# A change to a kernel

A Trainium2 kernel in raw Bass. Each change is traced through the code before it is run; then its result is given, and at the end why.

## The inputs

The reference program's inputs, by name, type and shape:

~~~text
L0_attn_a_x_in: float32 [8, 512, 128]
L0_attn_a_W_in: float32 [128, 256]
L0_attn_a_W_x: float32 [128, 160]
L0_attn_a_W_dt: float32 [128, 128]
L0_attn_a_b_dt: float32 [128]
L0_attn_a_A_log: float32 [128, 16]
L0_attn_a_D_param: float32 [128]
L0_attn_a_W_out: float32 [128, 128]
L0_attn_a_ln_g: float32 [128]
L0_attn_a_ln_b: float32 [128]
L0_attn_b_Wq: float32 [128, 128]
L0_attn_b_Wk: float32 [128, 128]
L0_attn_b_Wv: float32 [128, 128]
L0_attn_b_Wo: float32 [128, 128]
L0_attn_b_bo: float32 [128]
L0_ffn_w_gate: float32 [352, 128]
L0_ffn_w_up: float32 [352, 128]
L0_ffn_w_down: float32 [128, 352]
L1_attn_a_Wq: float32 [128, 1024]
L1_attn_a_Wk: float32 [128, 1024]
L1_attn_a_Wv: float32 [128, 1024]
L1_attn_a_Wo: float32 [1024, 128]
L1_attn_a_Wf: float32 [128, 16]
L1_attn_a_bf: float32 [16]
L1_attn_a_Wg: float32 [128, 1024]
L1_attn_a_qnw: float32 [1024]
L1_attn_a_knw: float32 [1024]
L1_attn_a_onw: float32 [64]
L1_attn_a_kconv_w: float32 [1024, 4]
L1_attn_a_vconv_w: float32 [1024, 4]
L1_attn_b_qkv_w: float32 [384, 128]
L1_attn_b_qkv_b: float32 [384]
L1_attn_b_out_w: float32 [128, 128]
L1_attn_b_out_b: float32 [128]
L1_ffn_weight: float32 [128, 128]
~~~

## The kernel

This version passes the check below. Parts that the changes do not touch are left out, as marked.

~~~python
from collections import namedtuple
from contextlib import ExitStack
import concourse.bass as bass
from concourse import mybir
F32 = mybir.dt.float32
BF16 = mybir.dt.bfloat16
I32 = mybir.dt.int32
ALU = mybir.AluOpType
ACT = mybir.ActivationFunctionType
AX_X = mybir.AxisListType.X
P = 128
D = 128
B = 8
T = 512
NT = T // P
N_STATE = 16
FF = 352
FQ = 16
FB = FF // FQ
KF = 3
HEADS_A = 16
DH_A = 64
GA = HEADS_A // 2
TAPS = 4
WIN = 2
# ... lines 26 to 30 left out
LATE = 2
# ... lines 32 to 59 left out
    def sb(self, name, shape, dt=F32):
        return self.stack.enter_context(self.nc.sbuf_tensor(f"{self.name}_{name}", shape, dt))
    def ps(self, name, shape, dt=F32):
        return self.stack.enter_context(self.nc.psum_tensor(f"{self.name}_ps_{name}", shape, dt))
    def sems(self, names):
        found = {n: self.nc.alloc_semaphore(f"{self.name}_{n}") for n in names.split()}
        self.used += found.values()
        return named(**found)
# ... lines 68 to 78 left out
def pipeline_pairs(engine, step, number=B):
# ... lines 80 to 187 left out
        scale = st.sb("scale", [P, nblk])
# ... lines 189 to 278 left out
def ssm_stages(nc, w, X, XN):
    with Stage(nc, "ssm") as outer:
# ... lines 281 to 401 left out
        with Stage(nc, "scan") as st:
            PAIRS = N_STATE // 2
# ... lines 404 to 520 left out
        with Stage(nc, "ln_ssm") as st:
# ... lines 522 to 527 left out
            with st.block() as block:
# ... lines 529 to 551 left out
                def _(dve):
# ... lines 553 to 559 left out
                    def scale(n):
# ... lines 561 to 572 left out
def ffn0_stages(nc, w, X):
    XB = P // FQ
    PAIRS = B // 2
    def widen(t, n):
        return t.rearrange("p (n o) -> p n o", o=1).broadcast_to([P, t.shape[1], n])
    with Stage(nc, "ffn") as outer:
        XQ = outer.sb("xq", [P, B, T])
        with Stage(nc, "fx") as st:
            TOK = 2 * NT
            NB = TOK * XB
            RING = 3
# ... lines 584 to 586 left out
            ssq, var, lnv, rough, v1, v2, rstd = (st.sb(n, [P, PAIRS, TOK]) for n in ("ssq", "var", "lnv", "rough", "v1", "v2", "rstd"))
# ... lines 588 to 590 left out
            with st.block() as block:
                @block.tensor
                def _(pe):
                    def center(g):
                        k, before = g % PAIRS, g - RING
# ... lines 596 to 600 left out
                        for t in range(TOK):
                            n, at = 2 * k + t // NT, t % NT * P
# ... lines 603 to 707 left out
        with Stage(nc, "fh") as st:
# ... lines 709 to 720 left out
            def real(j):
                return 0 <= j < G
            with st.block() as block:
                @block.tensor
                def _(pe):
# ... lines 726 to 733 left out
                    def turn(j):
                        pe.wait_ge(s.hq, j + 1)
                        pe.wait_ge(s.ht, 2 * j)
                        for c in range(KF):
                            cols = min(P, FF - c * P)
# ... lines 739 to 762 left out
                def _(act):
                    def gated(j):
# ... lines 765 to 921 left out
def norm_ffn1_stage(nc, w, X, out=None):
    HALF = B // 2
    with Stage(nc, "sf") as st:
# ... lines 925 to 932 left out
        with st.block() as block:
# ... lines 934 to 994 left out
            def _(dve):
# ... lines 996 to 1002 left out
                def scale(n):
# ... lines 1004 to 1029 left out
def forgetting_attention_stages(nc, w, X, XN):
    ncum_rows = nc.dram_tensor("ncum_rows", (P, KF, T), BF16, kind="Internal").ap()
    with Stage(nc, "fa") as outer:
        loaded, stored = outer.sems("loaded stored")
        held = named(
            wp=outer.sb("wp", [P, GA, 4, P]), wo=outer.sb("wo", [P, GA, P]), vec=outer.sb("vec", [P, GA, 3 + 2 * TAPS]), nc=outer.sb("nc", [P, KF, T], BF16), cr=[outer.sb(f"cr{k}", [P, T], BF16) for k in range(3)], mhl=outer.sb("mhl", [P, NT, 2, DH_A], BF16),
# ... lines 1036 to 1039 left out
def forget_gates(nc, w, XN, ncum_rows, held):
    with Stage(nc, "fg") as st:
        fps = st.ps("f", [P, T])
        ab, e, ln, mn, ng, cum, r1, r2, ones = (st.sb(n, [P, T]) for n in ("ab", "e", "ln", "mn", "ng", "cum", "r1", "r2", "ones"))
        NC, CR, MHL = held.nc, held.cr, held.mhl
        s = st.sems("ones zero made f ab e ln mn ng cum hi r1 mid r2 lo put")
        with st.block() as block:
# ... lines 1047 to 1072 left out
            def _(dve):
# ... lines 1074 to 1081 left out
                dve.memset(MHL[:, :, :, 0:3], 1.0).then_inc(s.made, 1)
# ... lines 1083 to 1087 left out
                dve.tensor_tensor(ng[:, :], ln[:, :], mn[:, :], ALU.subtract).then_inc(s.ng, 1)
                dve.wait_ge(s.ng, 1)
                dve.tensor_tensor_scan(cum[:, :], ones[:, :], ng[:, :], 0.0, ALU.mult, ALU.add).then_inc(s.cum, 1)
                dve.wait_ge(s.cum, 1)
                dve.tensor_copy(NC[:, 0, :], cum[:, :]).then_inc(s.hi, 1)
                dve.wait_ge(s.hi, 1)
                dve.tensor_tensor(r1[:, :], cum[:, :], NC[:, 0, :], ALU.subtract).then_inc(s.r1, 1)
                dve.wait_ge(s.r1, 1)
                dve.tensor_copy(NC[:, 1, :], r1[:, :]).then_inc(s.mid, 1)
                dve.wait_ge(s.mid, 1)
                dve.tensor_tensor(r2[:, :], r1[:, :], NC[:, 1, :], ALU.subtract).then_inc(s.r2, 1)
                dve.wait_ge(s.r2, 1)
                dve.tensor_copy(NC[:, 2, :], r2[:, :]).then_inc(s.lo, 1)
def forget_units(nc, w, X, XN, ncum_rows, held):
# ... lines 1102 to 1108 stand in the diff
    CUT = T // FOLD
    rows_dram = nc.dram_tensor("rms_rows", (U // WIN + 4, 96, CUT), F32, kind="Internal").ap()
    roots_dram = rows_dram.rearrange("j (r s) c -> j r (s c)", s=FOLD)
    def real(u):
        return 0 <= u < U
    def seen(u, each=1):
        return each * min(max(u, 0), U)
    def windows(i):
        q, o = i // WIN + 3, i // WIN - 1
        return (q if 0 <= q < U // WIN else None), (o if 0 <= o < U // WIN else None)
    def folded(j):
        return 32 * (min(j, U // WIN) + max(j - 4, 0))
    def rows_of(q, o):
        return slice(0 if q is not None else 64, 96 if o is not None else 64)
    with Stage(nc, "fu") as st:
        wp, wo, vec = held.wp, held.wo, held.vec
        qw, ow = st.sb("qw", [P, GA]), st.sb("ow", [P, GA])
        KV = st.sb("kv", [P, 2, T])
        VS = [st.sb(f"vs{k}", [P, T]) for k in range(2)]
        K = [st.sb(f"ks{k}", [P, T]) for k in range(KR)]
# ... lines 1129 to 1141 stand in the diff
        SG = st.sb("sg", [P, T])
        OG = [st.sb(f"og{k}", [P, T]) for k in range(2)]
        MS = st.sb("ms", [96, T])
        VAR, ROOT, STEP1, STEP2 = (st.sb(n, [96, CUT]) for n in ("var", "root", "step1", "step2"))
# ... lines 1146 to 1164 stand in the diff
                sp.wait_ge(held.loaded, 16 * (GA + 2))
                sp.wait_ge(held.stored, 16)
                for i in range(-AHEAD, U + OUT + 2):
                    u = i + 2
                    if real(u):
                        n, g = divmod(u, GA)
                        sp.wait_ge(s.sc, seen(u - 2, 3))
                        for h in range(2):
                            row = HEADS_A * n + 2 * g + h
                            sp.dma_start(CR[u % 3][64 * h:64 * h + KF, :], ncum_rows[row, :, :]).then_inc(crs[u % 3], 16)
                        sp.wait_ge(s.put, 16 * (u // WIN + 1))
                        sp.wait_ge(s.qn, u)
                        sp.wait_ge(s.kn, u)
                        for j in range(2):
                            for h in range(2):
                                row = ROWS * j + 2 * (u % WIN) + h
                                sp.dma_start(RB[head(h), j, :], roots_dram[u // WIN, row:row + 1, :].broadcast_to([64, T])).then_inc(s.rb, 16)
                    if i % WIN == 1 and windows(i - 3) != (None, None):
                        j, r = (i - 3) // WIN + 3, rows_of(*windows(i - 3))
                        sp.wait_ge(s.r, j + 1)
                        sp.wait_ge(s.put, 16 * j)
                        sp.dma_start(rows_dram[j, r, :], R[j % 2][r, :]).then_inc(s.put, 16)
# ... lines 1187 to 1193 left out
                    if i % WIN == 1 and windows(i - 1) != (None, None):
# ... lines 1195 to 1198 left out
                        for g in range(3):
                            if g < 2 and r.start == 0:
                                sp.dma_start(VAR[32 * g:32 * g + 32, :], MS[32 * g:32 * g + ROWS, :]).then_inc(s.fold, 16)
                            elif g == 2 and r.stop == 96:
                                for h in range(2):
                                    sp.dma_start(VAR[64 + 16 * h:80 + 16 * h, :], MS[64 + ROWS * h:64 + ROWS * h + WIN, :]).then_inc(s.fold, 16)
                for k in range(3):
                    sp.wait_ge(crs[k], 32 * len(range(k, U, 3)))
                sp.wait_ge(s.rb, 64 * U)
                sp.wait_ge(s.ro, 32 * U)
            @block.tensor
            def _(pe):
                def scores(b, blocks):
                    k, q, cr = KN[b % 3], QN[b % 3], CR[b % 3]
                    for t, at in blocks:
                        for h in range(2):
                            pe.matmul(sps[:, h, at:at + T - t * P], k[head(h), t * P:(t + 1) * P], q[head(h), t * P:T], start=(at == 0), stop=False)
                    pe.wait_ge(s.rr, b + 1)
                    for t, at in blocks:
                        for h in range(2):
                            pe.matmul(sps[:, h, at:at + T - t * P], cr[head(h), t * P:(t + 1) * P], RR[head(h), t * P:T], start=False, stop=False)
                    for t, at in blocks:
                        for j in range(2):
                            for h in range(2):
                                m = pe.matmul(sps[:, h, at:at + P], w.eye2[head(h), j, :], w.past2[head(h), j, :], start=False, stop=(j == 1 and t == blocks[-1][0]))
                    m.then_inc(s.sc, 1)
                def maximum(u, blocks):
# ... lines 1226 to 1232 stand in the diff
                    for t, at in blocks:
                        for j in range(2):
# ... lines 1235 to 1372 stand in the diff
                        act.wait_ge(s.fold, folded(q))
                        act.activation(MS[0:64, :], ssps[0:64, :], ACT.Identity, bias=w.eps_rms[0:64, 0:1]).then_inc(s.msq, 1)
                    if o is not None:
                        act.wait_ge(s.so, WIN * o + WIN)
                        act.wait_ge(s.fold, folded(o + 4))
                        for k, cols in THIRDS:
# ... lines 1379 to 1431 stand in the diff
                        dve.wait_ge(s.sc, seen(u - 2, 3))
# ... lines 1433 to 1498 stand in the diff
                pool.tensor_tensor(qw[:, :], vec[:, :, 0], vec[:, :, 1], ALU.mult).then_inc(s.set, 1)
                pool.wait_ge(s.set, 1)
                pool.tensor_scalar(qw[:, :], qw[:, :], 0.5 * DH_A ** -0.5, None, ALU.mult).then_inc(s.set, 1)
# ... lines 1502 to 1532 stand in the diff
                        pool.wait_ge(s.ya, j + 1)
                        pool.tensor_tensor(e, y, y, ALU.mult).then_inc(s.yb, 1)
                        pool.wait_ge(s.yb, j + 1)
                        pool.tensor_tensor(e, e, x, ALU.mult).then_inc(s.yc, 1)
                        pool.wait_ge(s.yc, j + 1)
# ... lines 1538 to 1547 stand in the diff
                        pool.tensor_tensor(e, e, x, ALU.mult).then_inc(s.yf, 1)
                        pool.wait_ge(s.yf, j + 1)
                        pool.tensor_scalar(f, e, 0.375, -1.25, ALU.mult, ALU.add).then_inc(s.yg, 1)
                        pool.wait_ge(s.yg, j + 1)
                        pool.tensor_tensor(f, f, e, ALU.mult).then_inc(s.yh, 1)
                        pool.wait_ge(s.yh, j + 1)
                        pool.tensor_scalar(f, f, 1.875, None, ALU.add).then_inc(s.yi, 1)
# ... lines 1555 to 1564 stand in the diff
        V = outer.sb("v", [P, B, T])
        stack = [outer.sb(f"stack{n}", [64 + ROPE_ROWS, HEADS_B // 2, T], BF16) for n in "qk"]
        parts = [outer.sb(n, [P, 2, B, T], BF16) for n in ("hi", "mid", "lo")]
        un = [outer.sb(f"un{k}", [P, 2, T]) for k in range(2)]
        first = outer.sems("first").first
        rope_project(nc, w, XN, V, parts_dram, stack, first, parts, un)
        rope_attend(nc, w, X, V, parts_dram, stack, first, parts, un)
def load_stack(sp, stack, parts_dram, n, pairs, sem):
    for r, (kp, qp) in enumerate(ROPE_ORDER):
        for j, part in ((0, qp), (1, kp)):
            src = parts_dram[part, j, :, n, :].rearrange("(p e d) t -> e d p t", e=2, d=DH_B)
# ... lines 1576 to 1578 left out
def rope_project(nc, w, XN, V, parts_dram, stack, first, parts, un):
    with Stage(nc, "rp") as st:
# ... lines 1581 to 1584 left out
        rb, rot, d1 = ([st.sb(f"{n}{k}", [P, 2, T]) for k in range(2)] for n in ("rb", "rot", "d1"))
        sq, cl, ln = (st.sb(n, [P, 2, T]) for n in ("sq", "cl", "ln"))
        s = st.sems("main comp v vc ra rb rot sq ss cl ln r un hi d1 mid lo put put0")
        def real(n):
            return 0 <= n < B
        with st.block() as block:
            @block.sync
            def _(sp):
                def put(n, sem):
# ... lines 1594 to 1688 left out
def rope_attend(nc, w, X, V, parts_dram, stack, first, parts, un):
    ROWS = ROPE_ROWS
    PAIRS = HEADS_B // 2
    GROUPS = HEADS_B // 4
    STEPS = GROUPS * NT
    U = 2 * STEPS
    LOAD = 16 * 4 * len(ROPE_ORDER)
    with Stage(nc, "rt") as st:
# ... lines 1697 to 1702 left out
        RING = 3
        sps = [st.ps(f"s{k}", [P, 2, T]) for k in range(RING)]
# ... lines 1705 to 1708 left out
        rest = [st.sb(f"rest{k}", [P, 2, T]) for k in range(LATE)]
# ... lines 1710 to 1714 left out
        with st.block() as block:
# ... lines 1716 to 1755 left out
            def _(pe):
                def scores(n, k, i):
                    q4, t = divmod(k, NT)
                    u = U * n + 2 * k + i
                    pe.wait_ge(s.exp, max(u - RING + 1, 0))
                    for e in range(2):
                        rows = slice(64 * e, 64 * e + ROWS)
                        m = pe.matmul(sps[u % RING][:, e, :], stack[1][rows, 2 * q4 + i, t * P:(t + 1) * P], stack[0][rows, 2 * q4 + i, :], start=True, stop=True)
                    m.then_inc(s.sc, 1)
                def values(n, k):
                    q4, t = divmod(k, NT)
                    pe.wait_ge(s.exp, U * n + 2 * k + 2)
                    if t == 0:
                        pe.wait_ge(s.osb, GROUPS * n + q4)
                        pe.wait_ge(s.va, NT * n + NT)
                    for j in range(4):
                        m = pe.matmul(ops[32 * j:32 * j + 32, :], va[:, t, 4 * q4 + j, :], pr[k % 2][j // 2][:, j % 2, :], start=(t == 0), stop=(t == NT - 1))
                    m.then_inc(s.pv, 1)
# ... lines 1774 to 1859 left out
def hybrid_kernel(nc, d, out, stop=99):
    Stage.opened.clear()
    with Stage(nc, "w") as st:
        X = st.sb("X", [P, B, T])
        XN = st.sb("XN", [P, B, T])
# ... lines 1865 to 1879 left out
        sems = st.sems("early loaded passed")
# ... lines 1881 to 1896 left out
        lo, hi = stop if isinstance(stop, tuple) else (0, stop)
# ... lines 1898 to 1901 left out
def constants():
# ... lines 1903 to 1908 left out
    head, low = np.arange(P) // DH_A, np.arange(P) % DH_A
# ... lines 1910 to 1940 left out
def layouts(x, i):
# ... lines 1942 to 1959 left out
    cols = [i["L1_attn_a_qnw"].reshape(GA, P, 1), i["L1_attn_a_knw"].reshape(GA, P, 1), np.broadcast_to(onw[None, :, None], (GA, P, 1)),
# ... lines 1961 to 1983 left out
~~~

## The check

Each version is built for the chip and then run in the instruction-level simulator with its race detector on. The run must end, and the outputs must be finite and agree with the reference within bounds. A version can fail by a data race, a semaphore race, a deadlock, NaN or inf, wrong values, a read of memory that it has not written, or a refusal by the build. The simulator fills memory that was never written with NaN and refuses most reads of bytes that still belong to an earlier tile.

## Change 1, to the kernel above

~~~diff
--- before.py
+++ after.py
@@ -1102,7 +1102,8 @@
     U = B * GA
     AHEAD = 4 * WIN
     OUT = WIN + 2
-    KR, VR, NR = 7, 8, 6
+    NEAR = 2
+    KR, VR, NR = 7, 3, 6
     THIRDS = ((0, slice(0, 171)), (1, slice(171, 342)), (3, slice(342, T)))
     ROWS = 2 * WIN
     FOLD = 32 // ROWS
@@ -1129,13 +1130,16 @@
         Q = [st.sb(f"qs{k}", [P, T]) for k in range(KR)]
         VT = [st.sb(f"vt{k}", [P, NT, P]) for k in range(VR)]
         NUM = [st.sb(f"num{k}", [P, T]) for k in range(NR)]
-        Q2, K2, N2 = (st.sb(n, [P, T]) for n in ("sqq", "sqk", "sqn"))
+        Q2 = [st.sb(f"sqq{k}", [P, T]) for k in range(2)]
+        K2, N2 = st.sb("sqk", [P, T]), st.sb("sqn", [P, T])
         P0 = [st.sb(f"p0{k}", [P, 2, T]) for k in range(2)]
         P13, P2 = st.sb("p13", [P, 2, T]), st.sb("p2", [P, 2, T // 2])
+        DS = st.sb("ds", [P, 2, T - P])
         RB, RO = st.sb("rb", [P, 2, T]), st.sb("ro", [P, T])
         QN = [st.sb(f"qn{k}", [P, T]) for k in range(3)]
         KN = [st.sb(f"kn{k}", [P, T]) for k in range(3)]
-        QM, KM = st.sb("qm", [P, T], BF16), st.sb("km", [P, T], BF16)
+        QM = [st.sb(f"qm{k}", [P, T], BF16) for k in range(2)]
+        KM = [st.sb(f"km{k}", [P, T], BF16) for k in range(2)]
         CR, MHL = held.cr, held.mhl
         RR = st.sb("rr", [P, T], BF16)
         nm = st.sb("nm", [P, NT, 2])
@@ -1146,19 +1150,17 @@
         R = [st.sb(f"r{k}", [96, CUT]) for k in range(2)]
         kvps, sps, mps = (st.ps(n, [P, 2, T]) for n in ("kv", "s", "m"))
         nps, ssps = st.ps("n", [P, T]), st.ps("ss", [P, T])
-        s = st.sems("set kvp tap t1 t2 cv th sk sv vt vc qp qc q2 k2 sa so dsq msq mso fold bits ya yb yc yd y1 ye yf yg yh yi r rb ro put cr0 cr1 cr2 qn kn qm km "
-                    "mx red hi ml rt rr sc ex pv d1 d2 ds n2 nc gp tg sg gated og wo x")
+        s = st.sems("set kp vp tapk tapv k1 k2 k3 v1 v2 v3 thk thv sk sv vt vc qp qc q2 kk sa so dsq msq mso fold bits ya yb yc yd y1 ye yf yg yh yi r rb ro put "
+                    "cr0 cr1 cr2 qn kn qm km mx red hi ml rt rr sc ex pv d1 d2 ds n2 nc gp tg sg gated og wo x")
         crs = (s.cr0, s.cr1, s.cr2)
         def head(h):
             return slice(64 * h, 64 * h + 64)
-        def second(a):
-            return a % 2 == 1 and a < AHEAD - 2
-        def projected(a, j):
-            return ((nps[:, :], sps[:, 1, :])[j]) if second(a) else kvps[:, j, :]
-        def taken(a):
-            return P13 if second(a) else KV
-        def emptied(a):
-            return max(a - 1, 0) if a < AHEAD - 1 else a
+        def place(a):
+            return 1 if a % 2 == 1 and a < AHEAD - NEAR else 0
+        def vacated(a):
+            return max(a - 1, 0) if a <= AHEAD - NEAR else a
+        def cleared(e):
+            return AHEAD - NEAR if e == 0 else 0
         with st.block() as block:
             @block.sync
             def _(sp):
@@ -1226,7 +1228,7 @@
                     cr = CR[u % 3]
                     for t, at in blocks:
                         for h in range(2):
-                            pe.matmul(mps[:, h, at:at + (t + 1) * P], QM[head(h), t * P:(t + 1) * P], KM[head(h), 0:(t + 1) * P], start=(at == 0), stop=False)
+                            pe.matmul(mps[:, h, at:at + (t + 1) * P], QM[u % 2][head(h), t * P:(t + 1) * P], KM[u % 2][head(h), 0:(t + 1) * P], start=(at == 0), stop=False)
                     for t, at in blocks:
                         for h in range(2):
                             pe.matmul(mps[:, h, at:at + (t + 1) * P], w.pick[head(h), :], cr[head(h), 0:(t + 1) * P], start=False, stop=False)
@@ -1235,138 +1237,154 @@
                             for h in range(2):
                                 m = pe.matmul(mps[:, h, at + t * P:at + (t + 1) * P], w.eye2[head(h), j, :], w.mask2[head(h), j, :], start=False, stop=(j == 1 and t == blocks[-1][0]))
                     m.then_inc(s.mx, 1)
-                def values(b, blocks):
-                    for t, p in blocks:
+                def values(p):
+                    for t, e in ((0, P0[p % 2]), (1, P13[:, :, 0:3 * P]), (3, P13[:, :, 3 * P:T]), (2, P2)):
                         for h in range(2):
-                            m = pe.matmul(nps[head(h), t * P:T], VT[b % VR][:, t, head(h)], p[:, h, :], start=(t == 0), stop=(t == 2))
+                            m = pe.matmul(nps[head(h), t * P:T], VT[p % VR][:, t, head(h)], e[:, h, :], start=(t == 0), stop=(t == 2))
                     m.then_inc(s.pv, 1)
+                def denominators(p, k, alone):
+                    first, rest = P0[p % 2], DS
+                    pe.matmul(ssps[96:P, 0:P], w.seld[:, 0, k, :], first[:, 0, 0:P], start=(k == 0), stop=False)
+                    pe.matmul(ssps[96:P, P:T], w.seld[:, 0, k, :], rest[:, 0, :], start=False, stop=False)
+                    pe.matmul(ssps[0:32, 0:P], w.seld[:, 1, k, :], first[:, 1, 0:P], start=(k == 0 and alone), stop=False)
+                    for q, cols in THIRDS:
+                        at = slice(max(cols.start, P), cols.stop)
+                        v = pe.matmul(ssps[32 * q:32 * q + 32, at], w.seld[:, 1, k, :], rest[:, 1, at.start - P:at.stop - P], start=(k == 0 and alone and q == 1), stop=(k == WIN - 1))
+                    v.then_inc(s.so, 1)
                 pe.wait_ge(held.loaded, 16 * (GA + 2))
-                for i in range(-AHEAD, U + OUT + 2):
-                    a, d, m, b, p, c, o = i + AHEAD, i + AHEAD - 1, i + 1, i, i - 1, i - OUT, i - OUT - 1
+                for i in range(-AHEAD, U + OUT + 3):
+                    a, d, e, f, m, b, p, c, o = i + AHEAD, i + AHEAD - 1, i + NEAR, i + NEAR - 1, i + 1, i, i - 1, i - OUT, i - OUT - 2
+                    if real(a):
+                        n, g = divmod(a, GA)
+                        pe.wait_ge(s.sk, vacated(a))
+                        pe.matmul(kvps[:, place(a), :], wp[:, g, 1, :], XN[:, n, :], start=True, stop=True).then_inc(s.kp, 1)
+                    if real(o) and o % 2:
+                        g = o % GA
+                        pe.wait_ge(s.red, seen(b + 1, 4))
+                        pe.wait_ge(s.og, o + 1)
+                        pe.matmul(mps[:, 0, :], wo[:, g - 1, :], OG[0][:, :], start=True, stop=False)
+                        pe.matmul(mps[:, 0, :], wo[:, g, :], OG[1][:, :], start=False, stop=True).then_inc(s.wo, 1)
+                    if real(a) or real(c):
+                        pe.wait_ge(s.ex, seen(b, 3))
+                    if real(c):
+                        n, g = divmod(c, GA)
+                        pe.matmul(sps[:, 1, :], wp[:, g, 3, :], XN[:, n, :], start=True, stop=True).then_inc(s.gp, 1)
+                    if real(a):
+                        n, g = divmod(a, GA)
+                        pe.wait_ge(s.q2, a)
+                        pe.matmul(sps[:, 0, :], wp[:, g, 0, :], XN[:, n, :], start=True, stop=True).then_inc(s.qp, 1)
+                    if real(b):
+                        pe.wait_ge(s.ml, b + 1)
+                        for t in range(NT):
+                            k = pe.transpose(mps[:, 1, :].bitcast(BF16)[:, t * P:(t + 1) * P], MHL[:, t, :, :].rearrange("p h c -> p (h c)"), w.identb[:, :])
+                        k.then_inc(s.rt, 1)
+                    if real(e):
+                        n, g = divmod(e, GA)
+                        pe.wait_ge(s.sk, cleared(e))
+                        pe.wait_ge(s.sv, e)
+                        pe.matmul(kvps[:, 1, :], wp[:, g, 2, :], XN[:, n, :], start=True, stop=True).then_inc(s.vp, 1)
+                    if real(f):
+                        pe.wait_ge(s.sv, f + 1)
+                        pe.wait_ge(s.vc, f)
+                        pe.wait_ge(s.nc, seen(p))
+                        for t in range(NT):
+                            k = pe.transpose(nps[:, t * P:(t + 1) * P], VS[f % 2][:, t * P:(t + 1) * P], w.ident[:, :])
+                        k.then_inc(s.vt, 1)
                     if real(b):
                         pe.wait_ge(s.qn, b + 1)
                         pe.wait_ge(s.kn, b + 1)
                         pe.wait_ge(crs[b % 3], 32 * (b // 3 + 1))
-                        pe.wait_ge(s.q2, seen(a))
-                        pe.wait_ge(s.sg, seen(c))
+                        pe.wait_ge(s.q2, seen(a + 1))
+                        pe.wait_ge(s.sg, seen(c + 1))
                         scores(b, ((0, 0),))
                     if real(m):
                         pe.wait_ge(s.qm, m + 1)
                         pe.wait_ge(s.km, m + 1)
                         pe.wait_ge(crs[m % 3], 32 * (m // 3 + 1))
-                        pe.wait_ge(s.rr, m)
-                        pe.wait_ge(s.vc, seen(d))
-                        pe.wait_ge(s.x, seen(o) // 2)
+                        pe.wait_ge(s.rr, seen(b + 1))
+                        pe.wait_ge(s.x, seen(o + 1) // 2)
                         maximum(m, ((3, 0),))
-                    if real(a):
-                        n, g = divmod(a, GA)
-                        pe.wait_ge(s.sk, emptied(a))
-                        pe.wait_ge(s.sv, emptied(a))
-                        for j in range(2):
-                            pe.matmul(projected(a, j), wp[:, g, 1 + j, :], XN[:, n, :], start=True, stop=True).then_inc(s.kvp, 1)
+                    if real(p):
+                        pe.wait_ge(s.vc, seen(f + 1))
+                        pe.wait_ge(s.ex, 3 * p + 3)
+                        pe.wait_ge(s.nc, p)
+                        values(p)
                     if real(b):
                         pe.wait_ge(s.ex, 3 * b + 1)
                         scores(b, ((1, 0), (3, 3 * P)))
                     if real(m):
                         pe.wait_ge(s.red, 4 * m + 1)
                         maximum(m, ((0, 0), (2, P)))
-                    if real(b):
-                        pe.wait_ge(s.vc, b + 1)
-                        pe.wait_ge(s.nc, b)
-                        values(b, ((0, P0[b % 2]),))
-                        pe.wait_ge(s.ex, 3 * b + 2)
-                        scores(b, ((2, 0),))
-                    if real(m):
-                        pe.wait_ge(s.red, 4 * m + 3)
-                        maximum(m, ((1, 0),))
                     k = d % WIN
                     if real(d):
                         pe.wait_ge(s.q2, d + 1)
-                        pe.wait_ge(s.k2, d + 1)
+                        pe.wait_ge(s.kk, d + 1)
                         pe.wait_ge(s.msq, d // WIN)
                     if real(p):
                         pe.wait_ge(s.n2, p + 1)
                         pe.wait_ge(s.ds, p + 1)
                         pe.wait_ge(s.mso, p // WIN)
                     if real(d):
-                        pe.matmul(ssps[0:32, :], w.selq[:, k, :], Q2[:, :], start=(k == 0), stop=(k == WIN - 1 and not real(p)))
+                        pe.matmul(ssps[0:32, :], w.selq[:, k, :], Q2[d % 2][:, :], start=(k == 0), stop=(k == WIN - 1 and not real(p)))
                         pe.matmul(ssps[32:64, :], w.selk[:, k, :], K2[:, :], start=(k == 0), stop=(k == WIN - 1 and not real(p))).then_inc(s.sa, 1)
                     if real(p):
                         pe.matmul(ssps[64:96, :], w.selo[:, k, :], N2[:, :], start=(k == 0), stop=(k == WIN - 1))
-                        pe.matmul(ssps[96:P, :], w.seld[:, 0, k, :], P0[p % 2][:, 0, :], start=(k == 0), stop=False)
-                        for q, cols in THIRDS:
-                            v = pe.matmul(ssps[32 * q:32 * q + 32, cols], w.seld[:, 1, k, :], P0[p % 2][:, 1, cols], start=(k == 0 and q < 2 and not real(d)), stop=(k == WIN - 1))
-                        v.then_inc(s.so, 1)
-                    if real(a) or real(c):
-                        pe.wait_ge(s.ex, seen(b + 1, 3))
-                    if real(a):
-                        n, g = divmod(a, GA)
-                        pe.wait_ge(s.q2, a)
-                        pe.matmul(sps[:, 0, :], wp[:, g, 0, :], XN[:, n, :], start=True, stop=True).then_inc(s.qp, 1)
-                    if real(c):
-                        n, g = divmod(c, GA)
-                        pe.wait_ge(s.sg, c)
-                        pe.matmul(sps[:, 1, :], wp[:, g, 3, :], XN[:, n, :], start=True, stop=True).then_inc(s.gp, 1)
-                    if real(d):
-                        pe.wait_ge(s.red, seen(m + 1, 4))
-                        pe.wait_ge(s.vc, d)
-                        pe.wait_ge(s.sv, d + 1)
-                        for t in range(NT):
-                            k = pe.transpose(mps[:, 1, t * P:(t + 1) * P], VS[d % 2][:, t * P:(t + 1) * P], w.ident[:, :])
-                        k.then_inc(s.vt, 1)
-                    if real(o) and o % 2:
-                        g = o % GA
-                        pe.wait_ge(s.red, seen(m + 1, 4))
-                        pe.wait_ge(s.x, o // 2)
-                        pe.wait_ge(s.og, o + 1)
-                        pe.matmul(mps[:, 0, :], wo[:, g - 1, :], OG[0][:, :], start=True, stop=False)
-                        pe.matmul(mps[:, 0, :], wo[:, g, :], OG[1][:, :], start=False, stop=True).then_inc(s.wo, 1)
+                        denominators(p, k, not real(d))
                     if real(b):
                         pe.wait_ge(s.ex, 3 * b + 2)
-                        values(b, ((1, P13[:, :, 0:3 * P]), (3, P13[:, :, 3 * P:T])))
-                        pe.wait_ge(s.ex, 3 * b + 3)
-                        values(b, ((2, P2),))
+                        scores(b, ((2, 0),))
                     if real(m):
-                        pe.wait_ge(s.vc, seen(d + 1))
-                        pe.wait_ge(s.ml, m + 1)
-                        for t in range(NT):
-                            k = pe.transpose(mps[:, 1, :].bitcast(BF16)[:, t * P:(t + 1) * P], MHL[:, t, :, :].rearrange("p h c -> p (h c)"), w.identb[:, :])
-                        k.then_inc(s.rt, 1)
+                        pe.wait_ge(s.red, 4 * m + 3)
+                        maximum(m, ((1, 0),))
             @block.scalar
             def _(act):
                 act.wait_ge(held.loaded, 16 * (GA + 2))
                 for i in range(-AHEAD, U + OUT + 1):
-                    a, d, m, b, p, c, u = i + AHEAD, i + AHEAD - 1, i + 1, i, i - 1, i - OUT, i + 2
+                    a, e, f, b, p, c, u = i + AHEAD, i + NEAR, i + NEAR - 1, i, i - 1, i - OUT, i + 2
                     q, o = windows(i - 1) if i % WIN == 1 else (None, None)
-                    def tanhs():
-                        if real(a):
-                            act.wait_ge(s.cv, 2 * a + 2)
-                            if second(a):
-                                act.activation(projected(a, 0), taken(a)[:, 0, :], ACT.Tanh, scale=0.5)
-                                act.activation(projected(a, 1), taken(a)[:, 1, :], ACT.Tanh, scale=0.5).then_inc(s.th, 1)
-                            else:
-                                act.activation(kvps[:, :, :], KV[:, :, :], ACT.Tanh, scale=0.5).then_inc(s.th, 1)
-                    def queries():
-                        if real(a):
-                            act.wait_ge(s.qp, a + 1)
-                            act.wait_ge(s.qn, seen(a - KR + 1))
-                            act.activation(Q[a % KR][:, :], sps[:, 0, :], ACT.Copy).then_inc(s.qc, 1)
-                            act.wait_ge(s.sa, a)
-                            act.activation(Q2[:, :], sps[:, 0, :], ACT.Square).then_inc(s.q2, 1)
-                    def gates():
-                        if real(c):
-                            act.wait_ge(s.gp, c + 1)
-                            act.wait_ge(s.gated, c)
-                            act.activation(SG[:, :], sps[:, 1, :], ACT.Tanh, scale=0.5).then_inc(s.tg, 1)
+                    def tap(a, j, at, ready, done):
+                        act.wait_ge(ready, a + 1)
+                        last = 3 + TAPS * j + TAPS - 1
+                        act.activation(KV[:, at, :], kvps[:, at, :], ACT.Copy, scale=vec[:, a % GA, last:last + 1]).then_inc(done, 1)
+                    def tanh(a, at, ready, done):
+                        act.wait_ge(ready, a + 1)
+                        act.activation(kvps[:, at, :], KV[:, at, :], ACT.Tanh, scale=0.5).then_inc(done, 1)
                     if real(p):
-                        act.wait_ge(s.pv, 3 * p + 3)
-                        act.wait_ge(s.so, p)
-                        act.activation(N2[:, :], nps[:, :], ACT.Square).then_inc(s.n2, 1)
-                        act.wait_ge(s.og, seen(p - NR + 1))
-                        act.activation(NUM[p % NR][:, :], nps[:, :], ACT.Copy).then_inc(s.nc, 1)
+                        act.wait_ge(s.sc, 3 * p + 3)
+                        act.wait_ge(s.pv, p)
+                        act.wait_ge(s.ds, p)
+                        act.activation(P2[:, :, :], sps[:, :, 0:T // 2], ACT.Exp).then_inc(s.ex, 1)
+                    if real(a):
+                        act.wait_ge(s.sk, vacated(a))
+                        tap(a, 0, place(a), s.kp, s.tapk)
+                    if real(c):
+                        act.wait_ge(s.gp, c + 1)
+                        act.wait_ge(s.gated, c)
+                        act.activation(SG[:, :], sps[:, 1, :], ACT.Tanh, scale=0.5).then_inc(s.tg, 1)
+                    if real(a):
+                        act.wait_ge(s.qp, a + 1)
+                        act.wait_ge(s.qn, seen(a - KR + 1))
+                        act.activation(Q[a % KR][:, :], sps[:, 0, :], ACT.Copy).then_inc(s.qc, 1)
+                        act.wait_ge(s.sa, max(a - 1, 0))
+                        act.activation(Q2[a % 2][:, :], sps[:, 0, :], ACT.Square).then_inc(s.q2, 1)
+                    if real(b):
+                        act.wait_ge(s.rt, b + 1)
+                        act.wait_ge(s.sc, 3 * b)
+                        act.activation(RR[:, :], mps[:, 1, :].bitcast(BF16)[:, 0:T], ACT.Copy).then_inc(s.rr, 1)
+                    if real(e):
+                        act.wait_ge(s.sk, cleared(e))
+                        act.wait_ge(s.sv, e)
+                        tap(e, 1, 1, s.vp, s.tapv)
+                    if real(f):
+                        act.wait_ge(s.vt, f + 1)
+                        act.wait_ge(s.pv, seen(f - VR + 1))
+                        act.activation(VT[f % VR][:, :, :].rearrange("p t c -> p (t c)"), nps[:, :], ACT.Copy).then_inc(s.vc, 1)
+                    if real(a):
+                        tanh(a, place(a), s.k3, s.thk)
                     if real(b):
                         act.wait_ge(s.sc, 3 * b + 1)
                         act.wait_ge(s.so, seen(b - 1))
+                        act.wait_ge(s.pv, seen(b - 1))
                         act.activation(P0[b % 2][:, :, :], sps[:, :, :], ACT.Exp).then_inc(s.ex, 1)
                     if q is not None:
                         act.wait_ge(s.sa, WIN * q + WIN)
@@ -1379,53 +1397,74 @@
                             act.activation(MS[64:96, cols], ssps[32 * k:32 * k + 32, cols], ACT.Square, scale=RMS_EPS ** 0.5).then_inc(s.dsq, 1)
                         act.wait_ge(s.dsq, 4 * o + 3)
                         act.activation(MS[64:64 + WIN, 0:342], ssps[96:96 + WIN, 0:342], ACT.Square, scale=RMS_EPS ** 0.5).then_inc(s.dsq, 1)
-                    if real(a):
-                        act.wait_ge(s.sk, emptied(a))
-                        act.wait_ge(s.sv, emptied(a))
-                        for j in range(2):
-                            act.wait_ge(s.kvp, 2 * a + j + 1)
-                            tap = 3 + TAPS * j + TAPS - 1
-                            act.activation(taken(a)[:, j, :], projected(a, j), ACT.Copy, scale=vec[:, a % GA, tap:tap + 1]).then_inc(s.tap, 1)
+                    if real(p):
+                        act.wait_ge(s.pv, p + 1)
+                        act.wait_ge(s.so, p)
+                        act.activation(N2[:, :], nps[:, :], ACT.Square).then_inc(s.n2, 1)
+                        act.wait_ge(s.og, seen(p - NR + 1))
+                        act.activation(NUM[p % NR][:, :], nps[:, :], ACT.Copy).then_inc(s.nc, 1)
+                    if real(e):
+                        tanh(e, 1, s.v3, s.thv)
                     if real(b):
                         act.wait_ge(s.sc, 3 * b + 2)
+                        act.wait_ge(s.pv, b)
                         act.wait_ge(s.ds, b)
                         act.activation(P13[:, :, :], sps[:, :, :], ACT.Exp).then_inc(s.ex, 1)
-                        act.wait_ge(s.sc, 3 * b + 3)
-                        act.activation(P2[:, :, :], sps[:, :, 0:T // 2], ACT.Exp).then_inc(s.ex, 1)
                     if real(u):
-                        act.wait_ge(s.mx, seen(u, 3))
+                        act.wait_ge(s.mx, seen(u - 1, 3))
                         act.wait_ge(s.qn, u + 1)
-                        act.activation(QM[:, :], QN[u % 3][:, :], ACT.Copy).then_inc(s.qm, 1)
+                        act.activation(QM[u % 2][:, :], QN[u % 3][:, :], ACT.Copy).then_inc(s.qm, 1)
                         act.wait_ge(s.kn, u + 1)
-                        act.activation(KM[:, :], KN[u % 3][:, :], ACT.Copy).then_inc(s.km, 1)
-                    def transposed():
-                        if real(d):
-                            act.wait_ge(s.vt, d + 1)
-                            act.wait_ge(s.pv, seen(d - VR + 1, 3))
-                            act.activation(VT[d % VR][:, :, :].rearrange("p t c -> p (t c)"), mps[:, 1, :], ACT.Copy).then_inc(s.vc, 1)
-                    if not real(m):
-                        queries()
-                        transposed()
-                        tanhs()
-                        gates()
-                    else:
-                        tanhs()
-                        queries()
-                        gates()
-                        transposed()
-                    if real(m):
-                        act.wait_ge(s.rt, m + 1)
-                        act.wait_ge(s.sc, 3 * m)
-                        act.activation(RR[:, :], mps[:, 1, :].bitcast(BF16)[:, 0:T], ACT.Copy).then_inc(s.rr, 1)
+                        act.activation(KM[u % 2][:, :], KN[u % 3][:, :], ACT.Copy).then_inc(s.km, 1)
             @block.vector
             def _(dve):
                 dve.wait_ge(held.loaded, 16 * (GA + 2))
-                for i in range(-AHEAD, U + OUT + 2):
-                    a, m, c, o, u = i + AHEAD, i + 1, i - OUT, i - OUT - 1, i + 2
+                for i in range(-AHEAD, U + OUT + 3):
+                    a, e, m, b, c, o, u = i + AHEAD, i + NEAR, i + 1, i, i - OUT, i - OUT - 1, i + 2
+                    q, v = windows(i - 1) if i % WIN == 1 else (None, None)
+                    def tap(a, j, k, at, before, done):
+                        dve.wait_ge(before, a + 1)
+                        w = 3 + TAPS * k + TAPS - 1 - j
+                        acc = KV[:, at, j:T]
+                        dve.scalar_tensor_tensor(acc, kvps[:, at, 0:T - j], vec[:, a % GA, w:w + 1], acc, ALU.mult, ALU.add).then_inc(done, 1)
+                    if real(b):
+                        dve.wait_ge(s.mx, 3 * b + 3)
+                        dve.tensor_reduce(nm[:, 1, :], mps[:, :, 0:2 * P], AX_X, ALU.max, negate=True).then_inc(s.red, 1)
+                        dve.wait_ge(s.red, 4 * b + 4)
+                        dve.wait_ge(s.rt, b)
+                        dve.tensor_copy(MHL[:, :, :, 3], nm[:, :, :]).then_inc(s.hi, 1)
+                        dve.wait_ge(s.hi, b + 1)
+                        dve.tensor_tensor(MHL[:, :, :, 4], nm[:, :, :], MHL[:, :, :, 3], ALU.subtract).then_inc(s.ml, 1)
+                    if real(a):
+                        tap(a, 1, 0, place(a), s.tapk, s.k1)
+                    if real(o - 1) and i % 2:
+                        n = (o - 1) // GA
+                        dve.wait_ge(s.wo, (o - 1) // 2 + 1)
+                        dve.tensor_tensor(X[:, n, :], X[:, n, :], mps[:, 0, :], ALU.add).then_inc(s.x, 1)
+                    if real(a):
+                        tap(a, 2, 0, place(a), s.k1, s.k2)
+                    if real(c):
+                        dve.wait_ge(s.tg, c + 1)
+                        dve.scalar_tensor_tensor(SG[:, :], SG[:, :], 1.0, sps[:, 1, :], ALU.add, ALU.mult).then_inc(s.sg, 1)
+                    if real(a):
+                        tap(a, 3, 0, place(a), s.k2, s.k3)
+                    if real(e):
+                        tap(e, 1, 1, 1, s.tapv, s.v1)
+                        tap(e, 2, 1, 1, s.v1, s.v2)
                     if real(m):
                         dve.wait_ge(s.mx, 3 * m + 1)
                         dve.wait_ge(s.ml, m)
                         dve.tensor_reduce(nm[:, 3, :], mps[:, :, :], AX_X, ALU.max, negate=True).then_inc(s.red, 1)
+                    if real(e):
+                        tap(e, 3, 1, 1, s.v2, s.v3)
+                    if v is not None:
+                        dve.wait_ge(s.dsq, 4 * (v + 1))
+                        dve.wait_ge(s.msq, min(v + 5, U // WIN))
+                        dve.scalar_tensor_tensor(MS[64:96, :], ssps[64:96, :], 1e-30, MS[64:96, :], ALU.add, ALU.add).then_inc(s.mso, 1)
+                    if real(a):
+                        dve.wait_ge(s.thk, a + 1)
+                        dve.wait_ge(s.kn, seen(a - KR + 1))
+                        dve.scalar_tensor_tensor(K[a % KR][:, :], kvps[:, place(a), :], 1.0, KV[:, place(a), :], ALU.add, ALU.mult).then_inc(s.sk, 1)
                     if real(u):
                         dve.wait_ge(s.rb, 64 * (u + 1))
                         dve.wait_ge(s.set, 4)
@@ -1433,66 +1472,24 @@
                         dve.wait_ge(s.qm, seen(u - 2))
                         dve.wait_ge(s.qc, u + 1)
                         dve.scalar_tensor_tensor(QN[u % 3][:, :], Q[u % KR][:, :], qw[:, u % GA:u % GA + 1], RB[:, 0, :], ALU.mult, ALU.mult).then_inc(s.qn, 1)
-                    q, v = windows(i - 1) if i % WIN == 1 else (None, None)
-                    if v is not None:
-                        dve.wait_ge(s.dsq, 4 * (v + 1))
-                        dve.wait_ge(s.msq, min(v + 5, U // WIN))
-                        dve.scalar_tensor_tensor(MS[64:96, :], ssps[64:96, :], 1e-30, MS[64:96, :], ALU.add, ALU.add).then_inc(s.mso, 1)
-                    def tap(j, k, before, done):
-                        dve.wait_ge(before, 2 * a + k + 1)
-                        at = 3 + TAPS * k + TAPS - 1 - j
-                        acc = taken(a)[:, k, j:T]
-                        dve.scalar_tensor_tensor(acc, projected(a, k)[:, 0:T - j], vec[:, a % GA, at:at + 1], acc, ALU.mult, ALU.add).then_inc(done, 1)
-                    if real(a):
-                        tap(1, 0, s.tap, s.t1)
-                        tap(1, 1, s.tap, s.t1)
-                        if v is None:
-                            tap(2, 0, s.t1, s.t2)
-                    if real(m):
-                        dve.wait_ge(s.mx, 3 * m + 2)
-                        dve.tensor_reduce(nm[:, 0, :], mps[:, :, 0:P], AX_X, ALU.max, negate=True).then_inc(s.red, 1)
-                        dve.tensor_reduce(nm[:, 2, :], mps[:, :, P:T], AX_X, ALU.max, negate=True).then_inc(s.red, 1)
-                    if real(a):
-                        if v is not None:
-                            tap(2, 0, s.t1, s.t2)
-                        tap(2, 1, s.t1, s.t2)
-                        tap(3, 0, s.t2, s.cv)
-                        tap(3, 1, s.t2, s.cv)
-                    if real(m):
-                        dve.wait_ge(s.mx, 3 * m + 3)
-                        dve.tensor_reduce(nm[:, 1, :], mps[:, :, 0:2 * P], AX_X, ALU.max, negate=True).then_inc(s.red, 1)
-                        dve.wait_ge(s.red, 4 * m + 4)
-                        dve.wait_ge(s.rt, m)
-                        dve.tensor_copy(MHL[:, :, :, 3], nm[:, :, :]).then_inc(s.hi, 1)
-                        dve.wait_ge(s.hi, m + 1)
-                        dve.tensor_tensor(MHL[:, :, :, 4], nm[:, :, :], MHL[:, :, :, 3], ALU.subtract).then_inc(s.ml, 1)
+                    if real(e):
+                        dve.wait_ge(s.thv, e + 1)
+                        dve.wait_ge(s.vt, max(e - 1, 0))
+                        dve.scalar_tensor_tensor(VS[e % 2][:, :], kvps[:, 1, :], 1.0, KV[:, 1, :], ALU.add, ALU.mult).then_inc(s.sv, 1)
                     if real(o):
                         dve.wait_ge(s.gated, o + 1)
                         dve.wait_ge(s.ro, 32 * (o + 1))
                         dve.wait_ge(s.wo, o // 2)
                         dve.scalar_tensor_tensor(OG[o % 2][:, :], NUM[o % NR][:, :], ow[:, o % GA:o % GA + 1], RO[:, :], ALU.mult, ALU.mult).then_inc(s.og, 1)
+                    if real(m):
+                        dve.wait_ge(s.mx, 3 * m + 2)
+                        dve.tensor_reduce(nm[:, 0, :], mps[:, :, 0:P], AX_X, ALU.max, negate=True).then_inc(s.red, 1)
+                        dve.tensor_reduce(nm[:, 2, :], mps[:, :, P:T], AX_X, ALU.max, negate=True).then_inc(s.red, 1)
                     if q is not None or v is not None:
                         j, r = (i - 1) // WIN + 3, slice(0, rows_of(q, v).stop)
                         dve.wait_ge(s.fold, folded(j + 1))
                         dve.wait_ge(s.r, j)
                         dve.tensor_scalar(ROOT[r, :].bitcast(I32), VAR[r, :].bitcast(I32), 1, 0x7fffffff, ALU.logical_shift_right, ALU.bitwise_xor).then_inc(s.bits, 1)
-                    def keys():
-                        if real(a):
-                            dve.wait_ge(s.th, a + 1)
-                            dve.wait_ge(s.kn, seen(a - KR + 1))
-                            dve.wait_ge(s.vt, a - 1 if a > 0 else 0)
-                            dve.scalar_tensor_tensor(K[a % KR][:, :], projected(a, 0), 1.0, taken(a)[:, 0, :], ALU.add, ALU.mult).then_inc(s.sk, 1)
-                            dve.scalar_tensor_tensor(VS[a % 2][:, :], projected(a, 1), 1.0, taken(a)[:, 1, :], ALU.add, ALU.mult).then_inc(s.sv, 1)
-                    def gates():
-                        if real(c):
-                            dve.wait_ge(s.tg, c + 1)
-                            dve.scalar_tensor_tensor(SG[:, :], SG[:, :], 1.0, sps[:, 1, :], ALU.add, ALU.mult).then_inc(s.sg, 1)
-                    keys()
-                    gates()
-                    if real(o) and o % 2:
-                        n = o // GA
-                        dve.wait_ge(s.wo, o // 2 + 1)
-                        dve.tensor_tensor(X[:, n, :], X[:, n, :], mps[:, 0, :], ALU.add).then_inc(s.x, 1)
             @block.gpsimd
             def _(pool):
                 pool.wait_ge(held.loaded, 16 * (GA + 2))
@@ -1502,31 +1499,34 @@
                 pool.tensor_scalar(ow[:, :], vec[:, :, 2], 0.25, None, ALU.mult).then_inc(s.set, 1)
                 pool.memset(SG[:, :], 0.0).then_inc(s.set, 1)
                 for i in range(-AHEAD, U + OUT + 1):
-                    d, b, c, u = i + AHEAD - 1, i, i - OUT, i + 2
+                    d, p, c, u = i + AHEAD - 1, i - 1, i - OUT, i + 2
+                    if real(p):
+                        pool.wait_ge(s.ex, 3 * p + 2)
+                        pool.wait_ge(s.so, p)
+                        pool.tensor_tensor(DS[:, :, :], P0[p % 2][:, :, P:T], P13[:, :, 0:3 * P], ALU.add).then_inc(s.d1, 1)
+                        pool.wait_ge(s.d1, p + 1)
+                        pool.wait_ge(s.ex, 3 * p + 3)
+                        tail = DS[:, :, P:3 * P]
+                        pool.tensor_tensor(tail, tail, P2[:, :, :], ALU.add).then_inc(s.d2, 1)
+                        pool.wait_ge(s.d2, p + 1)
+                        tail = DS[:, :, 2 * P:3 * P]
+                        pool.tensor_tensor(tail, tail, P13[:, :, 3 * P:T], ALU.add).then_inc(s.ds, 1)
                     if real(d):
                         pool.wait_ge(s.sk, d + 1)
                         pool.wait_ge(s.sa, d)
-                        pool.tensor_tensor(K2[:, :], K[d % KR][:, :], K[d % KR][:, :], ALU.mult).then_inc(s.k2, 1)
+                        pool.tensor_tensor(K2[:, :], K[d % KR][:, :], K[d % KR][:, :], ALU.mult).then_inc(s.kk, 1)
                     if real(u):
                         pool.wait_ge(s.rb, 64 * (u + 1))
                         pool.wait_ge(s.sc, seen(u - 2, 3))
                         pool.wait_ge(s.km, seen(u - 2))
                         pool.tensor_tensor(KN[u % 3][:, :], K[u % KR][:, :], RB[:, 1, :], ALU.mult).then_inc(s.kn, 1)
-                    if real(b):
-                        pool.wait_ge(s.ex, 3 * b + 2)
-                        pool.wait_ge(s.pv, 3 * b + 1)
-                        tail = P0[b % 2][:, :, P:T]
-                        pool.tensor_tensor(tail, tail, P13[:, :, 0:3 * P], ALU.add).then_inc(s.d1, 1)
-                        pool.wait_ge(s.d1, b + 1)
-                        pool.wait_ge(s.ex, 3 * b + 3)
-                        tail = P0[b % 2][:, :, 2 * P:T]
-                        pool.tensor_tensor(tail, tail, P2[:, :, :], ALU.add).then_inc(s.d2, 1)
-                        pool.wait_ge(s.d2, b + 1)
-                        tail = P0[b % 2][:, :, 3 * P:T]
-                        pool.tensor_tensor(tail, tail, P13[:, :, 3 * P:T], ALU.add).then_inc(s.ds, 1)
-                    q, o = windows(i - 1) if i % WIN == 1 else (None, None)
+                    if real(c):
+                        pool.wait_ge(s.sg, c + 1)
+                        pool.wait_ge(s.nc, c + 1)
+                        pool.tensor_tensor(NUM[c % NR][:, :], NUM[c % NR][:, :], SG[:, :], ALU.mult).then_inc(s.gated, 1)
+                    q, o = windows(i - 2) if i % WIN == 0 else (None, None)
                     if q is not None or o is not None:
-                        j, r = (i - 1) // WIN + 3, slice(0, rows_of(q, o).stop)
+                        j, r = (i - 2) // WIN + 3, slice(0, rows_of(q, o).stop)
                         x, y, e, f = VAR[r, :], ROOT[r, :], STEP1[r, :], STEP2[r, :]
                         pool.wait_ge(s.bits, j + 1)
                         pool.tensor_scalar(y, y, ROOT_SCALE, None, ALU.mult).then_inc(s.ya, 1)
@@ -1538,10 +1538,6 @@
                         pool.tensor_scalar(e, e, -0.5, 1.5, ALU.mult, ALU.add).then_inc(s.yd, 1)
                         pool.wait_ge(s.yd, j + 1)
                         pool.tensor_tensor(y, y, e, ALU.mult).then_inc(s.y1, 1)
-                    q, o = windows(i - 2) if i % WIN == 0 else (None, None)
-                    if q is not None or o is not None:
-                        j, r = (i - 2) // WIN + 3, slice(0, rows_of(q, o).stop)
-                        x, y, e, f = VAR[r, :], ROOT[r, :], STEP1[r, :], STEP2[r, :]
                         pool.wait_ge(s.y1, j + 1)
                         pool.tensor_tensor(e, y, y, ALU.mult).then_inc(s.ye, 1)
                         pool.wait_ge(s.ye, j + 1)
@@ -1555,10 +1551,6 @@
                         pool.wait_ge(s.yi, j + 1)
                         pool.wait_ge(s.put, 16 * max(j - 1, 0))
                         pool.tensor_tensor(R[j % 2][r, :], y, f, ALU.mult).then_inc(s.r, 1)
-                    if real(c):
-                        pool.wait_ge(s.sg, c + 1)
-                        pool.wait_ge(s.nc, c + 1)
-                        pool.tensor_tensor(NUM[c % NR][:, :], NUM[c % NR][:, :], SG[:, :], ALU.mult).then_inc(s.gated, 1)
 def rope_attention_stages(nc, w, X, XN):
     parts_dram = nc.dram_tensor("rope_parts", (3, 2, P, B, T), BF16, kind="Internal").ap()
     with Stage(nc, "ra") as outer:
~~~

### Trace

**Step 1. The diff in order.**
- Constants: `NEAR = 2`, `VR` 8→3.
- Buffers: `Q2`, `QM`, `KM` doubled and `DS` `[P,2,384]` added. Per partition: −5·2048 + 2048 + 2048 + 3072 = −3072 B.
- Semaphores: `kvp tap t1 t2 cv th k2` give way to `kp vp tapk tapv k1..k3 v1..v3 thk thv kk`.
- Helpers: `place`, `vacated`, `cleared` replace `second`, `projected`, `taken`, `emptied`.
- PE: `maximum` reads doubled `QM`/`KM`. `values` runs once per unit. `denominators` reads `P0` and `DS`. The loop is reordered and ends at i = 70; V is projected at e = i+2 and transposed at f = i+1 into `nps`.
- ACT: `P2`'s exp moves to the next trip, and taps and tanhs are split by K and V.
- DVE: the work is reordered, and the X add lags one trip more.
- Pool: `DS` sums are built at p, and both root halves run on even trips.

U = 64, AHEAD = 8, OUT = 4.

**Step 2. `kvps` and `KV` halves.** `place(a)` is 1 for a = 1, 3, 5 and otherwise 0. For a = 6 the last user of half 0 is a = 4, and `vacated(6)` = 5 covers it. For a = 7 it is 7. V starts at i = -2 with e = 0, and `cleared(0)` = 6 requires `sk` of a = 5. The chain kp → tapk → k1 → k2 → k3 → thk → sk has a wait at each hop, as does V's. Each half therefore has one owner at a time.

**Step 3. Does `VR = 3` overwrite a live `VT`?** At trip i, ACT writes f = i+1 after `act.wait_ge(s.pv, seen(f - VR + 1))`, which is i-1 and means `values(i-2)` has finished. Slot f%3 last held i-2. In `nps`, the transposes wait for `nc` ≥ p, and `values(p)` waits for `vc` ≥ f+1. At i = 63 f is 64 and the cap is 64. Both uses are ordered.

**Step 4. `P0`, `P13`, `P2`, `DS`.** `P0[b%2]` waits for `so` and `pv` ≥ b-1. PE counts `so` only after `ds`, so Pool's read is covered too. `P13` waits for `pv` ≥ b and `ds` ≥ b. `P2(p)` waits for `pv` and `ds` ≥ p. `DS` waits for `so` ≥ p. The column offsets fit: `DS[0:43]`, `[43:214]`, `[214:384]` match columns 128:171, 171:342, 342:512.

**Step 5. Written bits in `ssps`.** On quadrant 3 the k = 0 matmul over columns 0:P has start, which clears that bank's bits for the quadrant as the Trainium skill's PSUM page states. The P:T matmul without start then overwrites. When `alone`, quadrant 0 is cleared by its 0:P matmul and quadrant 1 by q = 1. With d real, `selq` and `selk` clear them. No partial sum is lost.

**Step 6. `mps`.** At odd i, `wo` waits for `red` ≥ 4(b+1) and `og` ≥ o+1. The removed wait is `pe.wait_ge(s.x, o // 2)`. While m is real, `maximum` waits for `x` ≥ seen(o+1)//2. At i = 65 (o = 59) no `x` wait remains, but `og` ≥ 60 comes from DVE trip 64, later in DVE's strict FIFO than the X add of trip 63. The last X add is i = 69, o-1 = 63, inside the longer range. Bank 1: `rt` follows `ml`, and `maximum(m)` follows `rr` ≥ b+1.

**Step 7. A middle trip for deadlock, i = 20.** PE's K projection needs `sk` from trip 19. ACT's `P2(19)` needs `sc` 60 from PE trip 19. `gp` needs `ex` 60. DVE's `ml(20)` needs `mx` 63 from PE trip 19. `rt`, `rr`, `vp`, `tapv` follow. `red` 4m+1 precedes DVE's `mso`, and PE's `ssps` waits (`n2`, `ds`, `kk`) lie on work ACT and Pool reach before needing `sc` 3b+2. No cycle appears on the printed lines. The omitted SP lines 1187 to 1198 cannot be judged.

**Step 8. `sps[:, 1, :]`, the gate projection.** The removed block had `pe.wait_ge(s.sg, c)` before the matmul. The new one is:
`if real(a) or real(c): pe.wait_ge(s.ex, seen(b, 3))`, then `pe.matmul(sps[:, 1, :], wp[:, g, 3, :], ...).then_inc(s.gp, 1)`.
The `sg` wait now stands only under `if real(b)`: `pe.wait_ge(s.sg, seen(c + 1))`. Does anything hold gate c until gate c-1 has been read once b is past 63?

- i = 63: c = 59, b is real, and PE waits for `sg` ≥ 60.
- i = 64: c = 60. Gate 59 is already read, so this trip is safe.
- i = 65: c = 61, o = 59 is odd. `og` ≥ 60 comes from DVE trip 64, where the gate op for c = 60 is issued before `OG` for o = 59, and DVE is FIFO. Safe.
- i = 66: c = 62, o = 60 is even, so the `wo` block with its waits is skipped. a = 74 is not real. The only wait is `ex` ≥ seen(66, 3) = 192, already met since trip 64 or 65.

After `gp` 62 on trip 65, PE has nothing left there: e, f, b, m, p (64) and d are all unreal. It goes directly to the matmul for c = 62.

**Step 9. The other side of that access.** For c = 61, ACT runs `act.wait_ge(s.gp, c + 1)` with value 62, then reads `sps[:, 1, :]` in the Tanh. DVE waits for `tg` ≥ 62 and reads the same bank in `scalar_tensor_tensor(SG, SG, 1.0, sps[:, 1, :], ...)`. PE's matmul for c = 62 waits for neither `tg` nor `sg`. The readers start only when the c = 61 matmul completes, exactly when the c = 62 matmul streams into the same bank and partitions. Nothing orders write 62 against either read of 61. This is also the bank collision the Trainium skill's PSUM page describes, with gate 61 possibly replaced by gate 62.

**Step 10. Do other edges share it?** At i = 67, c = 63 and o = 61, and `og` ≥ 62 orders the reads of gate 62. The unordered pair is c = 61 against c = 62. The query half has `pe.wait_ge(s.q2, a)`. `QM[u % 2]` waits for `mx` ≥ 3(u-1), covering u-2. `Q2[a % 2]` waits for `sa` ≥ a-1, covering a-2. Root work at even i needs `bits` from the odd trip before, and DVE's `r` ≥ j is met by the even trip before it.

**Step 11. Weighing.** One fault stands: at i = 66 PE writes `sps[:, 1, :]` with no wait on the readers of trip 65. It lies on every schedule, since no semaphore links the pair. Wrong gates could follow, but the race detector should meet the conflict first. Forecast: a data race in the drain trips.

Verdict before the run: it fails with a data race (chance of passing: 4 in 100).

### Result

The version failed with a data race.

~~~text
PsumBankConflict: PSUM bank conflict (core 0): Activation READ(fu1_ps_s) and the earlier PE WRITE(fu1_ps_s) both use PSUM bank 3, partitions 0-31, and nothing orders them: the earlier instruction is PE instruction #7359 and engine Activation is only synchronized with PE instructions through #7358.
Prior Instruction I-15321 :  PE Matmult wait:S[fu1_ex]>=192 out=[dt.float32@fu1_ps_s_set+512:[[1024, 128], [1, 512]]] in=[dt.float32@w1_XN_set+3584:[[4096, 128], [1, 512]], dt.float32@fa1_wp_set+3456:[[4096, 128], [1, 128]]] start_tensor_calc=True stop_tensor_calc=True tile_size=(128, 128) tile_position=(0, 0)  update:S[fu1_gp]++1
Current Instruction I-18649 : ACT Activation wait:S[fu1_gated]>=61 out=[dt.float32@fu1_sg_set:[[512, 128], [1, 512]]] in=[dt.float32@fu1_ps_s_set+512:[[1024, 128], [1, 512]], 0, 0.5, 0] func=ActivationFunctionType.Tanh  update:S[fu1_tg]++1
~~~

## Trying a fix

Steps 8 and 9 found it. PE #7359 reads XN at 3584 and `wp` at 3456, so n = 7, g = 6, c = 62. ACT's Tanh, waiting for `gated` ≥ 61, is c = 61 and knows PE through #7358. Restoring `pe.wait_ge(s.sg, c)` supplies the missing order against both readers.

~~~diff
--- before.py
+++ after.py
@@ -1269,4 +1269,5 @@
                     if real(c):
                         n, g = divmod(c, GA)
+                        pe.wait_ge(s.sg, c)
                         pe.matmul(sps[:, 1, :], wp[:, g, 3, :], XN[:, n, :], start=True, stop=True).then_inc(s.gp, 1)
                     if real(a):
~~~

At c = 62 the wait needs `sg` 62, which DVE raises after its own read of gate 61 and after `tg` 62, so both readers precede the write. While b is real, the previous trip already waited for that count. In the drain, `sg` 62 depends on PE only through `gp` 62, issued a trip earlier, so no cycle arises. No space changes. The remaining risk is a fault in the last trips that this one hid, or in left-out lines. Chance of passing: 91 in 100.

The patched version passed the check.

The run confirms that the restored wait removes the race in the simulator; the patched version was not run on a chip. It cures the fault and keeps the whole reordering, and the order it adds matters only in the drain. The forecast says `sg` 62 depends on PE "only through `gp` 62". DVE's X add at trip 65 comes first and waits for `wo` ≥ 30, which PE issues before this matmul, so no cycle arises.

## Why change 1 failed

The deciding rule comes from the code and the message: the writer of gate c has to wait until gate c-1 has been read. Before the change, `pe.wait_ge(s.sg, c)` directly in front of the matmul protected these lines on every trip, the drain included.

A chip could be harmed too, if the accesses overlap: the Trainium skill's PSUM page gives an error and wrong data for colliding reads, and gate 62 could replace gate 61 (not run).

The trace in hindsight. The forecast of the trace was right, and steps 8 and 9 decided it. Step 10 rightly confines the fault to one pair of trips.

The patched version passes with one added wait, so in the simulator no other fault shows in the buffers, written bits and `mps` of steps 2 to 6, nor the deadlock that step 7 looked for. Step 7 left SP's omitted lines unjudged, and the finding does not rest on them. The trace named no second fault.

To carry over. When a software-pipelined loop is reordered and a wait beside a write to a reused buffer moves under another stage's guard such as `if real(b)`, run the drain trips one by one, odd and even. Check there that each write is still ordered after the readers of the previous value, by its own wait or by another wait that implies it, as `og` does at i = 65 and 67.
